# A change to a kernel

A Trainium2 kernel in raw Bass. Each change is traced through the code before it is run; then its result is given, and at the end why.

## The inputs

The reference program's inputs, by name, type and shape:

~~~text
x: float32 [1250, 512]
src: int32 [20000]
dst: int32 [20000]
L0_gnn_W1: float32 [512, 1024]
L0_gnn_b1: float32 [1024]
L0_gnn_W2: float32 [1024, 512]
L0_gnn_b2: float32 [512]
L0_mix_w_qkv: float32 [1536, 512]
L0_mix_w_out: float32 [512, 512]
L0_mix_b_out: float32 [512]
L0_ffn_w_gating: float32 [512, 6]
L0_ffn_gamma: float32 [512]
L0_ffn_w1: float32 [6, 512, 256]
L0_ffn_w2: float32 [6, 256, 512]
~~~

## The kernel

This version passes the check below. Parts that the changes do not touch are left out, as marked.

~~~python
import concourse.bass as bass
from concourse import mybir
from contextlib import ExitStack, contextmanager
class Steps:
    def __init__(self, eng, sem):
        self.eng, self.sem, self.n, self.i, self.per = eng, sem, 0, None, 0
    def mark(self, ins):
        ins.then_inc(self.sem, 1)
        self.n += 1
    def wait(self):
        self.eng.wait_ge(self.sem, self.n if self.i is None else self.i * self.per + self.n)
    def link(self, ins):
        self.mark(ins)
        self.wait()
    @contextmanager
    def loop(self, count, per):
        base = self.n
# ... lines 18 to 23 left out
def gps_layer_kernel(nc, x_d, src_d, dst_d, dstt_d, W1_d, b1_d, W2_d, b2_d, wqkv_d, wout_d, bout_d, wg_d, gamma_d,
                     w1_d, w2_d, out_d, slots_d, yslots_d):
    fp32, fp16, i32, i16 = mybir.dt.float32, mybir.dt.float16, mybir.dt.int32, mybir.dt.int16
    ALU, ACT, AX = mybir.AluOpType, mybir.ActivationFunctionType, mybir.AxisListType
    ds = bass.ds
    N, D = x_d.shape
    H = W1_d.shape[1]
    EX, HE = w1_d.shape[0], w1_d.shape[2]
    B = 125
# ... lines 33 to 38 stand in the diff
    WC = NB * W
    TT = 4
    R = 4
    CH = [(0, 417), (417, 417), (834, 416)]
    P2 = NB // 2
    S6 = 64.0
# ... lines 45 to 50 left out
    BIG = 12582912.0
    EXACT = 2048.0
# ... lines 53 to 55 left out
    base = 16512
    PP = base
    Q = PP + 50048
    RR = Q + 57344
    S = RR + 20480
    T = S + 20480
    WO = T + 20480
    X = WO + 8192
    MI = X + 20480
    at = [MI]
    def sb(name, shape, dt, off):
        return nc.alloc_sbuf_tensor_at(name, shape, dt, offset=off)
    def misc(name, shape, dt):
        n = mybir.dt.size(dt) if hasattr(mybir.dt, "size") else {fp32: 4, i32: 4, fp16: 2, i16: 2}[dt]
        for s in shape[1:]:
            n *= s
        off = at[0]
        at[0] += (n + 31) // 32 * 32
        assert at[0] <= 229368, name
        return sb(name, shape, dt, off)
    xnT = sb("xnT", [128, KC, 2, N], fp16, PP)
    wqkv = sb("wqkv", [128, KC, 2, 3 * D], fp16, PP + 20032)
    Chi = sb("Chi", [B, NB, N], fp16, PP)
    Clo = sb("Clo", [B, NB, N], fp16, PP + 25024)
    oneb = sb("oneb", [B, ET * B], fp16, Q)
# ... lines 81 to 84 left out
    sel = sb("sel", [2 * KC, KC, 128], fp32, Q + 42048)
    rc8 = sb("rc8", [2 * KC, N], fp32, T + 8192)
    W1s = sb("W1s", [128, KC, 2, H], fp16, Q)
# ... lines 88 to 94 stand in the diff
    hThi = sb("hThi", [128, HC, N], fp16, RR)
    xe = sb("xe", [B, NB, 2, D], fp16, RR)
    wqst = sb("wqst", [128, KC, 3 * D], fp32, S)
    kv = sb("kv", [B, 2, 2, 2, D], fp16, S + 24576)
    xnt = sb("xnt", [B, 2, D], fp32, S + 32768)
    xhl = sb("xhl", [B, 2, 2, D], fp16, S + 36864)
    wost = sb("wost", [128, KC, D], fp32, S)
# ... lines 102 to 110 stand in the diff
    ex = sb("ex", [128, 2, 512], fp32, WO)
    kf = sb("kf", [B, 2, D], fp32, WO + 4096)
# ... lines 113 to 115 left out
    xv = sb("xv", [B, NB, D], fp32, X)
    xg = sb("xg", [B, NB, 2, D], fp16, X)
# ... lines 118 to 125 left out
    colb = misc("colb", [B, B], i16)
    idh = misc("idh", [128, 128], fp16)
    idf = misc("idf", [128, 128], fp32)
    onf = misc("onf", [B, 128], fp32)
    onh = misc("onh", [B, 128], fp16)
    zeh = misc("zeh", [B, 128], fp16)
# ... lines 132 to 134 left out
    srb = misc("srb", [B, ET], fp32)
    b64 = misc("b64", [128, HC], fp32)
    bcur = misc("bcur", [128, 2], fp32)
    large = misc("large", [B, 1], fp16)
    dmax = misc("dmax", [B, 1], fp32)
    code = misc("code", [B, NB, EX], fp32)
    tnum = misc("tnum", [B, EX, NB], fp32)
    oh16 = misc("oh16", [B, NB * EX], fp16)
    bia = misc("bia", [B, D], fp32)
# ... lines 144 to 152 left out
    tab = misc("tab", [1, 128], i32)
    flg = misc("flg", [1, 4], i32)
    st = misc("st", [B, NB, 6], fp32)
# ... lines 156 to 161 stand in the diff
    sm = misc("sm", [B, 2, 24], fp32)
    lg = misc("lg", [B, NB, EX], fp32)
# ... lines 164 to 168 left out
    i_de = sb("i_de", [B, ET], i32, PP + 46720 + 1024)
# ... lines 170 to 177 left out
    f_e = sb("f_e", [NW, 8], fp32, E0 + 3200)
    f_tri = sb("f_tri", [NW, NW + 7], fp32, E0 + 3264)
    f_s = sb("f_s", [B, 3, ET], fp32, E0 + 3584)
    rt = sb("rt", [B, 16, NB, EX], fp32, WO)
    bank = [nc.alloc_psum_tensor(f"bank{b}", [128, 512], fp32) for b in range(8)]
# ... lines 183 to 186 left out
    def claim(stage, counts, signalled=True):
        for b, n in counts.items():
            first[stage, b], told[stage, b] = uses[b], signals[b]
            uses[b] += n
            signals[b] += n * signalled
# ... lines 192 to 208 stand in the diff
    claim("l2", {0: P2, 1: P2})
    claim("xmT", {2: P2, 3: P2})
# ... lines 211 to 216 left out
    with ctx:
        def sem(name):
            return ctx.enter_context(nc.semaphore(name))
        full = [sem(f"bank{b}_written") for b in range(8)]
        free = [sem(f"bank{b}_read") for b in range(8)]
        def can_write(pe, stage, b, k=0):
            pe.wait_ge(free[b], first[stage, b] + k)
        def is_full(eng, stage, b, k=0):
            eng.wait_ge(full[b], k + (told[stage, b] + 1))
        def was_read(eng, stage, b, k=0):
            eng.wait_ge(free[b], k + (first[stage, b] + 1))
        x_in = [sem("x_in0"), sem("x_in1")]
        dt_in, de_in, se_in = sem("dst_tiles_in"), sem("dst_in"), sem("src_in")
        wq_in = [sem(f"wqkv_in{c}") for c in range(KC)]
        small_in, wo_in, bia_in = sem("small_in"), sem("wout_in"), sem("bias_in")
# ... lines 232 to 237 stand in the diff
        xn_ready, xhi_ready, xlo_ready = ([sem(f"{n}{u}") for u in range(2)] for n in ("xn", "xn_hi", "xn_lo"))
        wqhi, wqlo = sem("wqkv_hi"), sem("wqkv_lo")
        dsteps, asteps, psteps = sem("vector_step"), sem("scalar_step"), sem("gpsimd_step")
        ranges, counts = sem("tile_ranges"), sem("window_counts")
        kf_ready, khi, klo, vhi = ([sem(f"{n}{u}") for u in range(2)] for n in ("kf", "k_hi", "k_lo", "v_hi"))
        ctx_used = [sem("kv_used0"), sem("kv_used1")]
        onehots = sem("source_onehots")
        eq_free = [sem("exp_q_used0"), sem("exp_q_used1")]
# ... lines 246 to 254 stand in the diff
        h2hi = [sem("h2_hi0"), sem("h2_hi1")]
        gms = sem("gamma_scaled")
# ... lines 257 to 267 left out
        hid_h, hid_l = ([sem(f"{n}{u}") for u in range(2)] for n in ("hid_hi", "hid_lo"))
        y_out = [sem("y_out0"), sem("y_out1")]
        fin, stored = sem("final"), sem("stored")
        block = ctx.enter_context(nc.Block())
# ... lines 272 to 283 stand in the diff
                sp.dma_start(wqst[:, c, :], wq[:, c, :]).then_inc(wq_in[c], 16)
            sp.dma_start(wgs[:, :, :], wg_d.rearrange("(c p) e -> p c e", p=128)).then_inc(small_in, 16)
            sp.dma_start(b1s[:, :], b1_d).then_inc(small_in, 16)
            sp.dma_start(gam[:, :], gamma_d).then_inc(small_in, 16)
            sp.wait_ge(zrow_r, 1)
# ... lines 289 to 324 left out
            for h in range(2):
                sp.wait_ge(fin, 5 * h + 5)
                for a, b in HALVES:
                    sp.dma_start(oh[a:b, 5 * h:5 * h + 5, :], acc[a:b, 5 * h:5 * h + 5, :]).then_inc(stored, 16)
            sp.wait_ge(stored, 64)
# ... lines 330 to 335 stand in the diff
            for t in (onf, onh, tri, mbd, sel):
                pool.memset(t[:, :, :] if t is sel else t[:, :], 1.0).then_inc(cst0, 1)
            pool.memset(f_tri[:, :], 1.0).then_inc(cst0, 1)
            pool.iota(colv[:, :, :], [[B, NB], [-1, W]], base=0, channel_multiplier=0).then_inc(consts, 1)
            pool.iota(posw[:, :], [[W, NW]], base=0, channel_multiplier=0,
                      allow_small_or_imprecise_dtypes=True).then_inc(consts, 1)
# ... lines 342 to 348 stand in the diff
                      allow_small_or_imprecise_dtypes=True).then_inc(consts, 1)
            pool.iota(tix[:, 0:2], [[80, 2]], base=1, channel_multiplier=1,
                      allow_small_or_imprecise_dtypes=True).then_inc(consts, 1)
            pool.iota(tix[:, 2:4], [[-80, 2]], base=256, channel_multiplier=-1,
                      allow_small_or_imprecise_dtypes=True).then_inc(consts, 1)
# ... lines 354 to 365 left out
            pool.affine_select(out=v, in_=v, compare_op=ALU.is_ge, fill=0.0, base=-DH,
                               pattern=[[0, DH]], channel_multiplier=1).then_inc(consts, 1)
            pool.affine_select(out=sel[:, :, :], in_=sel[:, :, :], compare_op=ALU.is_ge, fill=0.0, base=0,
                               pattern=[[128, KC], [1, 128]], channel_multiplier=-DH).then_inc(sel_half, 1)
            pool.wait_ge(sel_half, 1)
            pool.affine_select(out=sel[:, :, :], in_=sel[:, :, :], compare_op=ALU.is_ge, fill=0.0, base=DH - 1,
                               pattern=[[-128, KC], [-1, 128]], channel_multiplier=DH).then_inc(consts, 1)
            b2row = b2_d.rearrange("(a n) -> a n", a=1).to_broadcast([B, D])
# ... lines 374 to 391 stand in the diff
                    o = n * KC * 2 * HE
                    w = w1s[:, o:o + KC * 2 * HE].rearrange("p (c h n) -> p c h n", c=KC, h=2)
# ... lines 394 to 415 left out
        def _(pe):
            for b in range(8):
                pe.sem_inc(full[b], 1)
                pe.sem_inc(free[b], 1)
            for u in range(2):
                pe.sem_inc(ctx_used[u], 1)
            def split_mm(out, lhs, rhs, start, stop, **kw):
# ... lines 423 to 429 stand in the diff
                    pe.wait_ge(xlo_ready[u], k + 2)
                    can_write(pe, "xT", u, k)
# ... lines 432 to 435 left out
                    last.then_inc(full[u], 1)
# ... lines 437 to 450 left out
            def ctx_block(k, u):
# ... lines 452 to 455 left out
                for p in range(KC):
                    cols = slice(128 * p, 128 * p + 128)
                    split_mm(bank[4][:, cols], lambda h: kv[:, u, 1, h, cols], lambda h: kv[:, u, 0, h, cols],
                             False, False, skip_group_check=True)
                    for h in range(2):
# ... lines 461 to 467 stand in the diff
            pe.wait_ge(ranges, 1)
            for n in range(4):
                last = pe.transpose(bank[7][0:NW, 80 * n:80 * n + 80],
# ... lines 471 to 485 stand in the diff
                    can_write(pe, "q", b, k)
                    for c in range(KC):
                        last = split_mm(bank[b][:, 0:n], lambda p: wqkv[:, c, p, ds(k * 256 + u * 128, 128)],
# ... lines 489 to 494 stand in the diff
                          skip_group_check=True).then_inc(full[b], 1)
            q_rows(0, 1)
# ... lines 497 to 499 left out
            for m in range(2):
                pe.wait_ge(eq_free[m], 7)
            for b, (a, m) in enumerate(CH):
                can_write(pe, "heads", b)
                for p in range(KC):
# ... lines 505 to 510 stand in the diff
            pe.wait_ge(cxlo, 1)
            for p in range(KC):
                b = 4 + p % 2
# ... lines 514 to 519 stand in the diff
                        was_read(pe, "heads", n)
                    can_write(pe, "den", b, p // 2)
# ... lines 522 to 528 stand in the diff
                    s0 = pe.value_load(tab[0:1, ds(w, 1)], min_val=0, max_val=NW * ET)
                s1 = pe.value_load(tab[0:1, ds(w + 1, 1)], min_val=0, max_val=NW * ET)
# ... lines 531 to 536 left out
                with pe.Fori(s0, s1) as n:
                    t = ((n - s0) * TT + b0).with_bounds(min_val=0, max_val=ET - TT)
                    pe.wait_ge(keyed, n + 1)
                    ones, dests = oneb[:, ds(t * B, TT * B)], ring[:, ds((n % R) * (TT * WC), TT * WC)]
# ... lines 541 to 545 left out
                pe.matmul(bank[b][0:B, 0:1], zeh[0:B, 0:B], zeh[0:B, 0:1], start=False, stop=True,
                          skip_group_check=True).then_inc(full[b], 1)
                return s1
            def mix(a, k, u):
# ... lines 550 to 559 left out
            with pe.Fori(0, P2) as k:
                s = None
                for j in range(JW):
                    s = window(k, j, s)
                    if j in (1, 3):
# ... lines 565 to 596 stand in the diff
                        can_write(pe, "l1", b, k)
                        cols = ds(k * 256 + u * 128, 128)
                        for s in range(NB - 1):
# ... lines 600 to 605 stand in the diff
                                    pe.matmul(bank[b][:, 0:n], xg[:, s, h, cols], Clo[:, s, a:a + n],
                                              start=False, stop=False)
# ... lines 608 to 610 left out
                        last.then_inc(full[b], 1)
# ... lines 612 to 729 left out
        def _(act):
# ... lines 731 to 747 left out
            def k_block(k, u):
# ... lines 749 to 751 left out
                act.activation(kf[:, u, :], bank[2 * u][0:B, :], ACT.Relu, scale=UN).then_inc(free[2 * u], 1)
                is_full(act, "kv", 2 * u + 1, k)
                act.wait_ge(ctx_used[u], k + 1)
                act.activation(kv[:, u, 1, 0, :], bank[2 * u + 1][0:B, :], ACT.Copy, scale=1.0 / S6)\
                    .then_inc(vhi[u], 1)
                act.wait_ge(kf_ready[u], k + 1)
                act.activation(kv[:, u, 0, 0, :], kf[:, u, :], ACT.Copy, scale=S6).then_inc(khi[u], 1)
# ... lines 759 to 764 stand in the diff
                for m in range(6):
                    (a, n), b = CH[m % 3], SETS[m // 3][m % 3]
                    is_full(act, "q", b, k)
                    act.wait_ge(eq_free[m % 2], k * 3 + (m // 2 + 1))
                    act.activation(ex[:, m % 2, 0:n], bank[b][:, 0:n], ACT.Exp, scale=UN * QS)
                    act.activation(qf[:, ds(k * 2 + m // 3, 1), a:a + n],
                                   bank[b][:, 0:n].rearrange("p (a n) -> p a n", a=1), ACT.Relu, scale=UN * QS)\
                        .then_inc(free[b], 1)
            act.wait_ge(wo_in, 16)
            for u in range(2):
                act.wait_ge(eq_free[u], 7)
            act.activation(wom[:, :, 0, :], wost[:, :, :], ACT.Copy, scale=S6).then_inc(wohi, 1)
            was_read(act, "ctx", 4)
            act.activation(cxs[:, :, 0, :], cxt[:, :, :], ACT.Copy).then_inc(cxhi, 1)
# ... lines 779 to 784 stand in the diff
                    act.activation(qq[:, p, 0, a:a + m], qf[:, p, a:a + m], ACT.Copy).then_inc(qhi, 1)
            with act.Fori(0, P2) as k:
                for j, b in enumerate(WB):
# ... lines 788 to 804 stand in the diff
            with act.Fori(0, 2) as k:
# ... lines 806 to 907 left out
        @block.vector
# ... lines 909 to 917 stand in the diff
                V.mark(last)
# ... lines 919 to 923 left out
            dve.reciprocal(rc[:, :], rc[:, :]).then_inc(rc1, 1)
            dve.wait_ge(rs1, 1)
            V.link(dve.tensor_scalar(rs64[:, :], rs[:, :], S6, None, ALU.mult))
            with dve.Fori(0, P2) as k:
                for u in range(2):
                    i = k * 2 + u
                    dve.wait_ge(xlo_ready[u], k + 1)
                    dve.tensor_scalar(xnt[:, u, :], xv[:, ds(i, 1), :].rearrange("p a n -> p (a n)"),
                                      mv[:, ds(i, 1), 0], rs64[:, ds(i, 1)],
                                      ALU.subtract, ALU.mult).then_inc(xn_ready[u], 1)
                for u in range(2):
                    dve.wait_ge(xhi_ready[u], k + 1)
                    dve.wait_ge(full[u], k + told["xT", u])
                    dve.tensor_tensor(xhl[:, u, 1, :], xnt[:, u, :], xhl[:, u, 0, :], ALU.subtract)\
                        .then_inc(xlo_ready[u], 1)
            for c in range(KC):
# ... lines 940 to 952 stand in the diff
            V.link(dve.tensor_copy(f_dt[:, :, :], i_dt[:, :, :]))
            V.mark(dve.tensor_reduce(f_mm[:, 0, :], f_dt[:, :, :], AX.X, ALU.min))
# ... lines 955 to 957 left out
            for r in range(2):
                V.mark(dve.tensor_scalar(f_in[:, 2, r, :], iow[:, :], f_mm[:, 1, r:r + 1], None, ALU.is_le))
                for q in range(2):
                    V.mark(dve.tensor_scalar(f_in[:, q, r, :], iow[:, :], f_mm[:, 0, r:r + 1],
                                             tix[:, 2 * q + r:2 * q + r + 1], ALU.is_ge, ALU.mult))
# ... lines 963 to 972 stand in the diff
            V.link(dve.tensor_tensor(f_e[:, 3:4], f_e[:, 5:6], f_e[:, 6:7], ALU.min))
            V.link(dve.tensor_tensor(f_e[:, 4:5], f_e[:, 4:5], f_e[:, 3:4], ALU.subtract))
            V.link(dve.tensor_scalar(f_e[:, 4:5], f_e[:, 4:5], 1.0 / TT, 0.5 - 0.5 / TT, ALU.mult, ALU.add))
# ... lines 976 to 984 stand in the diff
                    .then_inc(kf_ready[u], 1)
                dve.wait_ge(vhi[u], k + 1)
                dve.scalar_tensor_tensor(kv[:, u, 1, 1, :], bank[2 * u + 1][0:B, :], 1.0 / S6, kv[:, u, 1, 0, :],
                                         ALU.mult, ALU.subtract).then_inc(free[2 * u + 1], 1)
                dve.wait_ge(khi[u], k + 1)
                dve.scalar_tensor_tensor(kv[:, u, 0, 1, :], kf[:, u, :], S6, kv[:, u, 0, 0, :],
                                         ALU.mult, ALU.subtract).then_inc(klo[u], 1)
# ... lines 992 to 1002 stand in the diff
                last = dve.scalar_tensor_tensor(cxt[:, p, :], bank[4][:, 128 * p:128 * p + 128], CXS, mbd[:, :],
                                                ALU.mult, ALU.mult)
            last.then_inc(free[4], 1)
            V.link(dve.memset(ksum[:, :, :], 0.0))
            for p in range(KC):
# ... lines 1008 to 1013 stand in the diff
                    was_read(dve, "q", b, k)
                    q = qf[:, ds(k * 2 + m // 3, 1), a:a + n].rearrange("p a n -> p (a n)")
                    dve.scalar_tensor_tensor(q, ex[:, m % 2, 0:n], 1.0, q, ALU.min, ALU.add)\
                        .then_inc(eq_free[m % 2], 1)
# ... lines 1018 to 1021 left out
            dve.tensor_tensor(cxs[:, :, 1, :], cxt[:, :, :], cxs[:, :, 0, :], ALU.subtract).then_inc(cxlo, 1)
            for b, (a, m) in enumerate(CH):
# ... lines 1024 to 1029 stand in the diff
                dve.scalar_tensor_tensor(wom[:, p, 1, :], bank[b][:, :], 1.0 / 16, wom[:, p, 0, :],
                                         ALU.mult, ALU.subtract).then_inc(free[b], 1)
            for p in range(KC):
                for n, ((a, m), b) in enumerate(zip(CH, SETS[p % 2])):
                    is_full(dve, "den", b, p // 2)
                    dve.tensor_tensor(qf[:, p, a:a + m], qf[:, p, a:a + m], bank[b][:, 0:m], ALU.mult)\
                        .then_inc(qn_ready, 1)
# ... lines 1037 to 1043 stand in the diff
                w = k * JW + j
                if j == 0:
# ... lines 1046 to 1048 left out
                dve.wait_ge(full[WB[j - 2]], k + (told["win", WB[j - 2]] + (j >= 2)))
# ... lines 1050 to 1052 left out
                with dve.Fori(s0, s1) as n:
                    t = ((n - s0) * TT + b0).with_bounds(min_val=0, max_val=ET - TT)
                    dve.wait_ge(slots_free, n + 1)
                    keys, dests = key[:, ds(t, TT)], ring[:, ds((n % R) * (TT * WC), TT * WC)]
                    for v in range(TT):
                        last = dve.tensor_scalar(dests[:, v * WC:v * WC + WC],
                                                 colw[:, :, :].rearrange("p a n -> p (a n)"),
                                                 keys[:, v:v + 1], negw[:, ds(w, 1)], ALU.subtract, ALU.is_equal)
                    last.then_inc(keyed, 1)
# ... lines 1062 to 1070 stand in the diff
                dve.scalar_tensor_tensor(acc[:, i, :], bank[4 + u][0:B, :].rearrange("p (a n) -> p a n", a=1),
                                         2.0 ** -20, xv[:, i, :], ALU.mult, ALU.add).then_inc(free[4 + u], 1)
            def windows(k, first):
                s = None
                for j in range(JW):
# ... lines 1076 to 1078 left out
                    elif not first:
                        counts_low(k - 1, JW + j - 2)
                    if j == 3:
# ... lines 1082 to 1123 stand in the diff
                is_full(dve, "l1", b, k)
                dve.wait_ge(y_l[m % 2], k * 3 + (m // 2 + 1))
                dve.tensor_tensor(ftmp[:, m % 2, 0:n], bank[b][:, 0:n], dbc[:, a:a + n], ALU.mult)\
                    .then_inc(free[b], 1)
# ... lines 1128 to 1294 left out
~~~

## The check

Each version is built for the chip and then run in the instruction-level simulator with its race detector on. The run must end, and the outputs must be finite and agree with the reference within bounds. A version can fail by a data race, a semaphore race, a deadlock, NaN or inf, wrong values, a read of memory that it has not written, or a refusal by the build. The simulator fills memory that was never written with NaN and refuses most reads of bytes that still belong to an earlier tile.

## Change 1, to the kernel above

~~~diff
--- before.py
+++ after.py
@@ -33,6 +33,7 @@
     NB = N // B
     KC, HC, EC = D // 128, H // 128, HE // 128
     ET = src_d.shape[1]
+    EB = ET // NB
     W = 50
     NW = N // W
     JW = 2 * B // W
@@ -88,7 +89,7 @@
     W2s = sb("W2s", [128, HC, 2, D], fp16, Q + 16384)
     gstage = sb("gstage", [128, 3, 1024], fp32, Q + 32768)
     hTlo = sb("hTlo", [128, HC, N], fp16, Q + 32768)
-    ftmp = sb("ftmp", [128, 2, 512], fp32, Q + 52800)
+    ftmp = sb("ftmp", [128, 2, 512], fp32, WO)
     w1s = sb("w1s", [128, EX * KC * 2 * HE], fp16, Q)
     w2s = sb("w2s", [128, EX * EC * 2 * D], fp16, Q + 24576)
     qf = sb("qf", [128, KC, N], fp32, RR)
@@ -102,9 +103,13 @@
     cxt = sb("cxt", [128, KC, 128], fp32, T)
     cxs = sb("cxs", [128, KC, 2, 128], fp16, T + 2048)
     qq = sb("qq", [128, KC, 2, N], fp16, S)
-    dbc = sb("dbc", [128, N], fp32, RR)
-    diag = sb("diag", [B, NB, B], fp32, S)
-    xgt = sb("xgt", [B, 2, D], fp32, S + 8192)
+    dbc = sb("dbc", [128, N], fp32, Q + 51456)
+    diag = sb("diag", [B, NB, B], fp32, T + 13312)
+    xgt = sb("xgt", [B, 2, D], fp32, Q + 46208)
+    doh = sb("doh", [B, 2, EB * B], fp16, RR)
+    boh = sb("boh", [B, ET, NB], fp16, Q + 46208)
+    drb = sb("drb", [B, ET], fp32, Q + 49408)
+    dbl = sb("dbl", [B, ET], fp32, Q + 50048)
     y1T = sb("y1T", [128, KC, 2, N], fp16, S)
     est = sb("est", [128, 5, 1024], fp32, S)
     acc = sb("acc", [B, NB, D], fp32, T)
@@ -156,6 +161,9 @@
     mv = misc("mv", [B, NB, 2], fp32)
     rs = misc("rs", [B, NB], fp32)
     rs64 = misc("rs64", [B, NB], fp32)
+    rsg = misc("rsg", [B, NB], fp32)
+    degc = misc("degc", [B, NB], fp32)
+    mark = misc("mark", [B, NW], fp32)
     dinv = misc("dinv", [B, NB], fp32)
     dv64 = misc("dv64", [B, NB], fp32)
     rc = misc("rc", [B, NB], fp32)
@@ -192,17 +200,18 @@
     WB = [0, 1, 2, 3, 6]
     SETS = [(0, 1, 2), (3, 6, 7)]
     claim("xT", {0: P2, 1: P2})
-    claim("rng", {7: 1, 6: 1})
+    claim("deg", {6: 1})
+    claim("rng", {7: 2})
     claim("kv", {0: P2, 1: P2, 2: P2, 3: P2})
     claim("ctx", {4: 1, 5: 1})
     claim("q", {b: 2 for s in SETS for b in s})
     claim("heads", {0: 1, 1: 1, 2: 1})
     claim("M", {4: 2, 5: 2})
+    claim("large", {6: 1})
+    claim("dbc", {3: 1, 7: 1, 6: 1})
     claim("den", {b: 2 for s in SETS for b in s})
     claim("win", {b: P2 for b in WB})
     claim("mix", {4: P2, 5: P2})
-    claim("deg", {7: 1, 5: 1})
-    claim("dbc", {0: 1, 1: 1, 2: 1})
     claim("l1", {b: 2 for s in SETS for b in s})
     claim("w1", {b: 4 for s in SETS for b in s})
     claim("w2", {4: P2, 5: P2})
@@ -232,6 +241,7 @@
         g_in = [sem(f"gcn_weight_in{b}") for b in range(3)]
         e_in = [sem(f"expert_in{b}") for b in range(5)]
         consts = sem("constants")
+        consts0 = sem("first_constants")
         cst0, sel_half = sem("constants_cleared"), sem("heads_one_sided")
         bias_added = sem("bias_added")
         rc1, rs1 = sem("var_reciprocal"), sem("rstd")
@@ -246,9 +256,11 @@
         wohi, wolo = sem("wout_hi"), sem("wout_lo")
         cxhi, cxlo = sem("context_hi"), sem("context_lo")
         mhi, qn_ready, qhi = sem("M_hi"), sem("q_scaled"), sem("q_hi")
+        rsg_r = sem("rstd_by_degree")
+        dst_keys = sem("dst_blocks_known")
         looped, keyed, slots_free, chi = sem("window_loops"), sem("tile_keyed"), sem("ring_slots"), sem("counts_hi")
         deg_rc, dinv_r, diag_r, ind_r = (sem(n) for n in ("deg_reciprocal", "dinv", "diag", "large"))
-        xg_t, xg_h, xg_l = ([sem(f"{n}{u}") for u in range(2)] for n in ("xg_t", "xg_hi", "xg_lo"))
+        xg_t, xg_h, xg_l = sem("xg_t"), sem("xg_hi"), sem("xg_lo")
         ghi, glo = sem("gcn_weight_hi"), sem("gcn_weight_lo")
         y_h, y_l = ([sem(f"{n}{u}") for u in range(2)] for n in ("y_hi", "y_lo"))
         h_h, h_l = ([sem(f"{n}{u}") for u in range(2)] for n in ("h_hi", "h_lo"))
@@ -272,12 +284,12 @@
         HALVES = ((0, 112), (112, B))
         @block.sync
         def _(sp):
+            sp.dma_start(i_de[:, :], dst_d).then_inc(de_in, 16)
             xh = x_d.rearrange("(t p) f -> p t f", p=B)
             for h in range(2):
                 for a, b in HALVES:
                     sp.dma_start(xv[a:b, 5 * h:5 * h + 5, :], xh[a:b, 5 * h:5 * h + 5, :]).then_inc(x_in[h], 16)
             sp.dma_start(i_dt[:, :, :], dstt_d.rearrange("(r p) e -> p r e", p=80)).then_inc(dt_in, 16)
-            sp.dma_start(i_de[:, :], dst_d).then_inc(de_in, 16)
             sp.dma_start(i_se[:, :], src_d).then_inc(se_in, 16)
             wq = wqkv_d.rearrange("(c p) n -> p c n", p=128)
             for c in range(KC):
@@ -330,6 +342,11 @@
         @block.gpsimd
         def _(pool):
             S_ = Steps(pool, psteps)
+            pool.iota(colb[:, :], [[1, B]], base=0, channel_multiplier=0).then_inc(consts0, 1)
+            pool.iota(code[:, :, :], [[0, NB], [-1, EX]], base=EX, channel_multiplier=0,
+                      allow_small_or_imprecise_dtypes=True)
+            pool.iota(tnum[:, :, :], [[0, EX], [1, NB]], base=0, channel_multiplier=0,
+                      allow_small_or_imprecise_dtypes=True).then_inc(consts0, 1)
             pool.memset(zrow[:, :], 0.0).then_inc(zrow_r, 1)
             for t in (idh, idf, zeh):
                 pool.memset(t[:, :], 0.0).then_inc(cst0, 1)
@@ -342,7 +359,6 @@
             pool.iota(negp[:, :], [[0, 1]], base=0, channel_multiplier=-1,
                       allow_small_or_imprecise_dtypes=True).then_inc(consts, 1)
             pool.iota(colw[:, :, :], [[N, NB], [1, W]], base=0, channel_multiplier=0).then_inc(consts, 1)
-            pool.iota(colb[:, :], [[1, B]], base=0, channel_multiplier=0).then_inc(consts, 1)
             pool.iota(negw[:, :], [[-W, NW]], base=0, channel_multiplier=0,
                       allow_small_or_imprecise_dtypes=True).then_inc(consts, 1)
             pool.iota(iow[:, :], [[1, NW]], base=0, channel_multiplier=0,
@@ -374,18 +390,23 @@
             borow = bout_d.rearrange("(a n) -> a n", a=1).to_broadcast([B, D])
             pool.dma_start(bia[:, :], b2row).then_inc(bia_in, 16)
             pool.dma_start(bst[:, :], borow).then_inc(bia_in, 16)
-            pool.iota(code[:, :, :], [[0, NB], [-1, EX]], base=EX, channel_multiplier=0,
-                      allow_small_or_imprecise_dtypes=True)
-            pool.iota(tnum[:, :, :], [[0, EX], [1, NB]], base=0, channel_multiplier=0,
-                      allow_small_or_imprecise_dtypes=True).then_inc(consts, 1)
             pool.wait_ge(bia_in, 32)
             S_.link(pool.tensor_tensor(out=bia[:, :], in0=bia[:, :], in1=bst[:, :], op=ALU.add))
-            with pool.Fori(0, P2) as i:
-                for u in range(2):
-                    was_read(pool, "mix", 4 + u, i)
-                    a = acc[:, ds(i * 2 + u, 1), :]
-                    pool.tensor_tensor(out=a, in0=a, in1=bia[:, :].rearrange("p (a n) -> p a n", a=1), op=ALU.add)\
-                        .then_inc(bias_added, 1)
+            pool.wait_ge(rsg_r, 1)
+            for i in range(NB):
+                u, k = i % 2, i // 2
+                was_read(pool, "mix", 4 + u, k)
+                if i > 1:
+                    pool.wait_ge(xg_l, i - 1)
+                pool.tensor_scalar(out=xgt[:, u, :], in0=xv[:, i, :], scalar1=mv[:, i, 0:1], scalar2=rsg[:, i:i + 1],
+                                   op0=ALU.subtract, op1=ALU.mult).then_inc(xg_t, 1)
+                pool.tensor_tensor(out=acc[:, i, :], in0=acc[:, i, :], in1=bia[:, :], op=ALU.add)\
+                    .then_inc(bias_added, 1)
+                pool.wait_ge(xg_t, i + 1)
+                pool.tensor_copy(out=xg[:, i, 0, :], in_=xgt[:, u, :]).then_inc(xg_h, 1)
+                pool.wait_ge(xg_h, i + 1)
+                pool.tensor_tensor(out=xg[:, i, 1, :], in0=xgt[:, u, :], in1=xg[:, i, 0, :], op=ALU.subtract)\
+                    .then_inc(xg_l, 1)
             for n in range(2 * EX):
                 pool.wait_ge(ehi, n + 1)
                 if n < EX:
@@ -423,7 +444,7 @@
                 for n, (a, b) in enumerate(((0, 0), (0, 1), (1, 0))):
                     last = pe.matmul(out, lhs(a), rhs(b), start=start and n == 0, stop=stop and n == 2, **kw)
                 return last
-            pe.wait_ge(consts, 10)
+            pe.wait_ge(consts, 9)
             with pe.Fori(0, P2) as k:
                 for u in range(2):
                     pe.wait_ge(xhi_ready[u], k + 1)
@@ -461,7 +482,17 @@
                         last = pe.matmul(bank[5][:, p:p + 1], kv[:, u, 0, h, cols], onh[:, 0:1],
                                          start=False, stop=False, skip_group_check=True)
                 last.then_inc(ctx_used[u], 1)
-            pe.wait_ge(consts, 16)
+            pe.wait_ge(consts, 15)
+            pe.wait_ge(dst_keys, 1)
+            def degrees(k, u):
+                pe.wait_ge(onehots, k * 2 + (u + 1))
+                for v in range(EB):
+                    pe.matmul(bank[6][0:B, 0:NB], doh[:, u, v * B:v * B + B],
+                              boh[:, ds(k * (2 * EB) + (u * EB + v), 1), :].rearrange("p a n -> p (a n)"),
+                              start=False, stop=False, skip_group_check=True)
+            can_write(pe, "deg", 6)
+            pe.matmul(bank[6][0:B, 0:NB], zeh[0:B, 0:B], zeh[0:B, 0:NB], start=True, stop=False,
+                      skip_group_check=True)
             for b in (4, 5):
                 pe.matmul(bank[b][:, 0:1], zeh[:, :], zeh[:, 0:1], start=True, stop=False, skip_group_check=True)
             kv_block(0, 0)
@@ -471,15 +502,19 @@
                                     f_g[:, n // 2, n % 2, :], idf[0:80, 0:80])
             last.then_inc(full[7], 1)
             pe.wait_ge(counts, 1)
-            pe.matmul(bank[6][0:1, 0:NW + 1], f_e[:, 2:3], f_tri[:, 0:NW + 1], start=True, stop=True)
-            pe.matmul(bank[6][0:1, 64:64 + NW], f_e[:, 3:4], idf[0:NW, 0:NW], start=True, stop=True)\
-                .then_inc(full[6], 1)
+            was_read(pe, "rng", 7, 0)
+            pe.matmul(bank[7][0:1, 0:NW + 1], f_e[:, 2:3], f_tri[:, 0:NW + 1], start=True, stop=True)
+            pe.matmul(bank[7][0:1, 64:64 + NW], f_e[:, 3:4], idf[0:NW, 0:NW], start=True, stop=True)\
+                .then_inc(full[7], 1)
             with pe.Fori(0, P2 - 1) as k:
                 kv_block(k, 1)
+                degrees(k, 0)
                 ctx_block(k, 0)
                 kv_block(k + 1, 0)
+                degrees(k, 1)
                 ctx_block(k, 1)
             kv_block(P2 - 1, 1)
+            degrees(P2 - 1, 0)
             ctx_block(P2 - 1, 0)
             def q_rows(k, u):
                 for (a, n), b in zip(CH, SETS[u]):
@@ -489,6 +524,9 @@
                                         lambda p: xnT[:, c, p, a:a + n], c == 0, c == KC - 1)
                     last.then_inc(full[b], 1)
             q_rows(0, 0)
+            degrees(P2 - 1, 1)
+            pe.matmul(bank[6][0:B, 0:NB], zeh[0:B, 0:B], zeh[0:B, 0:NB], start=False, stop=True,
+                      skip_group_check=True).then_inc(full[6], 1)
             ctx_block(P2 - 1, 1)
             for b in (4, 5):
                 pe.matmul(bank[b][:, 0:1], zeh[:, :], zeh[:, 0:1], start=False, stop=True,
@@ -505,6 +543,9 @@
                     last = pe.matmul(bank[b][0:2 * KC, 0:m], ksum[:, p, :], qf[:, p, a:a + m],
                                      start=(p == 0), stop=(p == KC - 1))
                 last.then_inc(full[b], 1)
+            can_write(pe, "large", 6)
+            pe.wait_ge(ind_r, 1)
+            pe.matmul(bank[6][0:1, 0:1], large[:, 0:1], onh[:, 0:1], start=True, stop=True).then_inc(full[6], 1)
             pe.wait_ge(wohi, 1)
             pe.wait_ge(wolo, 1)
             pe.wait_ge(cxhi, 1)
@@ -514,6 +555,14 @@
                 can_write(pe, "M", b, p // 2)
                 split_mm(bank[b][:, :], lambda h: cxs[:, p, h, :], lambda h: wom[:, p, h, :], True, True)\
                     .then_inc(full[b], 1)
+            pe.wait_ge(diag_r, 1)
+            for i in range(NB):
+                b, o = (3, 7, 6)[i // 4], B * (i % 4)
+                if i % 4 == 0:
+                    can_write(pe, "dbc", b)
+                last = pe.matmul(bank[b][:, o:o + B], onf[:, :], diag[:, i, :], start=True, stop=True)
+                if i % 4 == 3 or i == NB - 1:
+                    last.then_inc(full[b], 1)
             for p in range(KC):
                 for n, ((a, m), b) in enumerate(zip(CH, SETS[p % 2])):
                     if p == 0:
@@ -522,7 +571,7 @@
                     pe.matmul(bank[b][:, 0:m], sel[:, p, :], rc8[:, a:a + m], start=True, stop=True)\
                         .then_inc(full[b], 1)
             pe.wait_ge(onehots, NB)
-            was_read(pe, "rng", 6)
+            was_read(pe, "rng", 7, 1)
             def window(k, j, s0):
                 w, b = k * JW + j, WB[j]
                 if j == 0:
@@ -565,32 +614,9 @@
                         mix(k * 2 + j // 2, k, j // 2)
             for b in WB:
                 was_read(pe, "win", b, P2 - 1)
-            can_write(pe, "deg", 7)
-            def degree(i):
-                for a in range(NB):
-                    for h, C in enumerate((Chi, Clo)):
-                        last = pe.matmul(bank[7][0:B, ds(i, 1)], C[:, a, ds(i * B, B)], onh[:, 0:1],
-                                         start=(a == 0 and h == 0), stop=(a == NB - 1 and h == 1))
-                return last
-            with pe.Fori(0, NB - 1) as i:
-                degree(i)
-            degree(NB - 1).then_inc(full[7], 1)
-            can_write(pe, "deg", 5)
-            pe.wait_ge(ind_r, 1)
-            pe.matmul(bank[5][0:1, 0:1], large[:, 0:1], onh[:, 0:1], start=True, stop=True).then_inc(full[5], 1)
-            pe.wait_ge(diag_r, 1)
-            for i in range(NB):
-                b, o = i // 4, B * (i % 4)
-                if i % 4 == 0:
-                    can_write(pe, "dbc", b)
-                last = pe.matmul(bank[b][:, o:o + B], onf[:, :], diag[:, i, :], start=True, stop=True)
-                if i % 4 == 3 or i == NB - 1:
-                    last.then_inc(full[b], 1)
-            was_read(pe, "deg", 5)
+            was_read(pe, "large", 6)
             some_low = pe.value_load(flg[0:1, 0:1], min_val=0, max_val=1)
-            for u in range(2):
-                pe.wait_ge(xg_h[u], P2)
-                pe.wait_ge(xg_l[u], P2 + 1)
+            pe.wait_ge(xg_l, NB - 1)
             with pe.Fori(0, 2) as k:
                 for u in range(2):
                     for (a, n), b in zip(CH, SETS[u]):
@@ -600,6 +626,7 @@
                             for h in range(2):
                                 pe.matmul(bank[b][:, 0:n], xg[:, s, h, cols], Chi[:, s, a:a + n],
                                           start=(s == 0 and h == 0), stop=False)
+                        pe.wait_ge(xg_l, NB)
                         with pe.If(some_low > 0):
                             for s in range(NB):
                                 for h in range(2):
@@ -759,6 +786,8 @@
             with act.Fori(0, P2) as k:
                 k_block(k, 0)
                 k_block(k, 1)
+            act.wait_ge(deg_rc, 1)
+            act.activation(dinv[:, :], rc[:, :], ACT.Sqrt).then_inc(dinv_r, 1)
             for u in range(2):
                 act.wait_ge(klo[u], P2 + 1)
             with act.Fori(0, 2) as k:
@@ -779,6 +808,10 @@
             for p in range(KC):
                 is_full(act, "M", 4 + p % 2, p // 2)
                 act.activation(wom[:, p, 0, :], bank[4 + p % 2][:, :], ACT.Copy, scale=1.0 / 16).then_inc(mhi, 1)
+            for i, b in enumerate((3, 7, 6)):
+                is_full(act, "dbc", b)
+                m = min(4 * B, N - 4 * B * i)
+                act.activation(dbc[:, 4 * B * i:4 * B * i + m], bank[b][:, 0:m], ACT.Copy).then_inc(free[b], 1)
             for p in range(KC):
                 for n, (a, m) in enumerate(CH):
                     act.wait_ge(qn_ready, 3 * p + n + 1)
@@ -788,17 +821,6 @@
                     is_full(act, "win", b, k)
                     act.activation(Chi[:, :, ds(k * (2 * B) + j * W, W)],
                                    bank[b][0:B, 0:WC].rearrange("p (a n) -> p a n", n=W), ACT.Copy).then_inc(chi, 1)
-            act.wait_ge(deg_rc, 1)
-            act.activation(dinv[:, :], rc[:, :], ACT.Sqrt).then_inc(dinv_r, 1)
-            with act.Fori(0, P2) as k:
-                for u in range(2):
-                    act.wait_ge(xg_t[u], k + 1)
-                    act.activation(xg[:, ds(k * 2 + u, 1), 0, :],
-                                   xgt[:, u, :].rearrange("p (a n) -> p a n", a=1), ACT.Copy).then_inc(xg_h[u], 1)
-            for b in range(3):
-                is_full(act, "dbc", b)
-                m = min(4 * B, N - 4 * B * b)
-                act.activation(dbc[:, 4 * B * b:4 * B * b + m], bank[b][:, 0:m], ACT.Copy).then_inc(free[b], 1)
             for n in range(KC):
                 act.wait_ge(g_in[n % 3], 16 * (n // 3 + 1))
                 act.activation(W1s[:, n, 0, :], gstage[:, n % 3, :], ACT.Copy, scale=S6).then_inc(ghi, 1)
@@ -909,9 +931,18 @@
         def _(dve):
             V = Steps(dve, dsteps)
             dve.sem_inc(slots_free, R)
-            for s in (xlo_ready, klo, eq_free, xg_l, y_l, h_l, hid_l):
+            for s in (xlo_ready, klo, eq_free, y_l, h_l, hid_l):
                 for u in range(2):
                     dve.sem_inc(s[u], 1)
+            dve.wait_ge(consts0, 2)
+            dve.wait_ge(de_in, 16)
+            V.link(dve.tensor_copy(f_s[:, 2, :], i_de[:, :]))
+            V.link(dve.tensor_scalar(dbl[:, :], f_s[:, 2, :], 1.0 / B, -0.5 + 0.5 / B, ALU.mult, ALU.add))
+            V.link(dve.tensor_scalar(dbl[:, :], dbl[:, :], BIG, BIG, ALU.add, ALU.subtract))
+            V.mark(dve.scalar_tensor_tensor(drb[:, :], dbl[:, :], -float(B), f_s[:, 2, :], ALU.mult, ALU.add))
+            dve.tensor_tensor(boh[:, :, :], dbl[:, :].rearrange("p (t n) -> p t n", n=1).to_broadcast([B, ET, NB]),
+                              tnum[:, 0, :].rearrange("p (t n) -> p t n", t=1).to_broadcast([B, ET, NB]),
+                              ALU.is_equal).then_inc(dst_keys, 1)
             for i in range(NB):
                 dve.wait_ge(x_in[i // 5], 32)
                 last = dve.bn_stats(st[:, i, :], xv[:, i, :])
@@ -940,13 +971,11 @@
                 dve.wait_ge(wqhi, c + 1)
                 dve.scalar_tensor_tensor(wqkv[:, c, 1, :], wqst[:, c, :], S6, wqkv[:, c, 0, :],
                                          ALU.mult, ALU.subtract).then_inc(wqlo, 1)
-            dve.wait_ge(consts, 12)
+            dve.wait_ge(consts, 15)
             dve.wait_ge(se_in, 16)
-            dve.wait_ge(de_in, 16)
             V.link(dve.tensor_copy(f_s[:, 0, :], i_se[:, :]))
             V.link(dve.tensor_scalar(f_s[:, 1, :], f_s[:, 0, :], 1.0 / B, -0.5 + 0.5 / B, ALU.mult, ALU.add))
             V.link(dve.tensor_scalar(f_s[:, 1, :], f_s[:, 1, :], BIG, BIG, ALU.add, ALU.subtract))
-            V.link(dve.tensor_copy(f_s[:, 2, :], i_de[:, :]))
             V.mark(dve.scalar_tensor_tensor(srb[:, :], f_s[:, 1, :], -float(B), f_s[:, 0, :], ALU.mult, ALU.add))
             V.link(dve.scalar_tensor_tensor(key[:, :], f_s[:, 1, :], float(N), f_s[:, 2, :], ALU.mult, ALU.add))
             dve.wait_ge(dt_in, 16)
@@ -963,10 +992,10 @@
             V.wait()
             dve.tensor_tensor(f_g[:, 0, :, :], f_in[:, 0, :, :], f_in[:, 2, :, :], ALU.mult)
             dve.tensor_tensor(f_g[:, 1, :, :], f_in[:, 1, :, :], f_in[:, 2, :, :], ALU.mult).then_inc(ranges, 1)
-            is_full(dve, "rng", 7)
+            is_full(dve, "rng", 7, 0)
             dve.tensor_reduce(f_e[:, 0:2], bank[7][0:NW, 0:320].rearrange("p (q n) -> p q n", q=2), AX.X, ALU.max)\
                 .then_inc(free[7], 1)
-            was_read(dve, "rng", 7)
+            was_read(dve, "rng", 7, 0)
             V.mark(dve.tensor_scalar(f_e[:, 4:5], f_e[:, 0:1], 1.0, None, ALU.max))
             V.link(dve.tensor_scalar(f_e[:, 5:6], f_e[:, 1:2], -1.0, 256.0, ALU.mult, ALU.add))
             V.link(dve.tensor_scalar(f_e[:, 6:7], f_e[:, 4:5], 1.0, None, ALU.subtract))
@@ -976,9 +1005,9 @@
             V.link(dve.tensor_scalar(f_e[:, 2:3], f_e[:, 4:5], BIG, BIG, ALU.add, ALU.subtract))
             V.link(dve.tensor_scalar(f_e[:, 5:6], f_e[:, 2:3], -float(TT), float(ET), ALU.mult, ALU.add))
             dve.tensor_tensor(f_e[:, 3:4], f_e[:, 3:4], f_e[:, 5:6], ALU.min).then_inc(counts, 1)
-            is_full(dve, "rng", 6)
-            dve.tensor_copy(tab[0:1, 0:NW + 1], bank[6][0:1, 0:NW + 1])
-            dve.tensor_copy(tab[0:1, 64:64 + NW], bank[6][0:1, 64:64 + NW]).then_inc(free[6], 1)
+            is_full(dve, "rng", 7, 1)
+            dve.tensor_copy(tab[0:1, 0:NW + 1], bank[7][0:1, 0:NW + 1])
+            dve.tensor_copy(tab[0:1, 64:64 + NW], bank[7][0:1, 64:64 + NW]).then_inc(free[7], 1)
             def k_low(k, u):
                 was_read(dve, "kv", 2 * u, k)
                 dve.scalar_tensor_tensor(kf[:, u, :], ex[0:B, u, :], 1.0, kf[:, u, :], ALU.min, ALU.add)\
@@ -992,11 +1021,21 @@
             with dve.Fori(0, P2) as k:
                 for u in range(2):
                     k_low(k, u)
-                    for s in range(ET // NB):
-                        t = k * (2 * ET // NB) + (u * (ET // NB) + s)
-                        last = dve.tensor_scalar(oneb[:, ds(t * B, B)], colb[:, :], srb[:, ds(t, 1)], None,
+                    dve.wait_ge(ctx_used[u], k + 1)
+                    first_tile = k * (2 * EB) + u * EB
+                    ones = oneb[:, ds(first_tile * B, EB * B)]
+                    rows, dests = srb[:, ds(first_tile, EB)], drb[:, ds(first_tile, EB)]
+                    for v in range(EB):
+                        dve.tensor_scalar(ones[:, v * B:v * B + B], colb[:, :], rows[:, v:v + 1], None, ALU.is_equal)
+                        last = dve.tensor_scalar(doh[:, u, v * B:v * B + B], colb[:, :], dests[:, v:v + 1], None,
                                                  ALU.is_equal)
                     last.then_inc(onehots, 1)
+            is_full(dve, "deg", 6)
+            dve.tensor_scalar(degc[:, :], bank[6][0:B, 0:NB], 1.0, None, ALU.add).then_inc(free[6], 1)
+            was_read(dve, "deg", 6)
+            dve.reciprocal(rc[:, :], degc[:, :]).then_inc(deg_rc, 1)
+            V.link(dve.tensor_reduce(dmax[:, :], degc[:, :], AX.X, ALU.max))
+            dve.tensor_scalar(large[:, :], dmax[:, :], EXACT, None, ALU.is_gt).then_inc(ind_r, 1)
             is_full(dve, "ctx", 4)
             is_full(dve, "ctx", 5)
             for p in range(KC):
@@ -1008,6 +1047,12 @@
                 last = dve.tensor_scalar(ksum[:, p, 2 * p:2 * p + 2], mbd[:, 0:128:DH], bank[5][:, p:p + 1], BDS,
                                          ALU.mult, ALU.mult)
             last.then_inc(free[5], 1)
+            dve.wait_ge(dinv_r, 1)
+            for i in range(NB):
+                last = dve.tensor_scalar(diag[:, i, :], idf[0:B, 0:B], dinv[:, i:i + 1], None, ALU.mult)
+            last.then_inc(diag_r, 1)
+            V.mark(dve.tensor_scalar(dv64[:, :], dinv[:, :], 1.0 / S6, None, ALU.mult))
+            dve.tensor_tensor(rsg[:, :], rs64[:, :], dinv[:, :], ALU.mult).then_inc(rsg_r, 1)
             with dve.Fori(0, 2) as k:
                 for m in range(6):
                     (a, n), b = CH[m % 3], SETS[m // 3][m % 3]
@@ -1024,6 +1069,8 @@
                 is_full(dve, "heads", b)
                 V.link(dve.tensor_scalar(rc8[:, a:a + m], bank[b][0:2 * KC, 0:m], 1e-8 / (N * 1024.0), None, ALU.add))
                 dve.reciprocal(rc8[:, a:a + m], rc8[:, a:a + m]).then_inc(free[b], 1)
+            is_full(dve, "large", 6)
+            dve.tensor_scalar(flg[0:1, 0:1], bank[6][0:1, 0:1], 0.0, None, ALU.is_gt).then_inc(free[6], 1)
             for p in range(KC):
                 b = 4 + p % 2
                 dve.wait_ge(mhi, p + 1)
@@ -1037,7 +1084,7 @@
                     dve.wait_ge(qhi, 3 * p + n + 1)
                     dve.tensor_tensor(qq[:, p, 1, a:a + m], qf[:, p, a:a + m], qq[:, p, 0, a:a + m], ALU.subtract)\
                         .then_inc(free[b], 1)
-            was_read(dve, "rng", 6)
+            was_read(dve, "rng", 7, 1)
             dve.wait_ge(cleared, 16)
             was_read(dve, "den", 7, 1)
             def window(k, j, s0):
@@ -1062,9 +1109,12 @@
                 return s1
             def counts_low(k, j):
                 cols = ds(k * (2 * B) + j * W, W)
+                with dve.If(some_low > 0):
+                    dve.wait_ge(chi, k * JW + (j + 1))
+                    dve.tensor_tensor(Clo[:, :, cols], bank[WB[j]][0:B, 0:WC].rearrange("p (a n) -> p a n", n=W),
+                                      Chi[:, :, cols], ALU.subtract)
                 dve.wait_ge(chi, k * JW + (j + 1))
-                dve.tensor_tensor(Clo[:, :, cols], bank[WB[j]][0:B, 0:WC].rearrange("p (a n) -> p a n", n=W),
-                                  Chi[:, :, cols], ALU.subtract).then_inc(free[WB[j]], 1)
+                dve.tensor_copy(mark[:, ds(k * JW + j, 1)], bank[WB[j]][0:B, 0:1]).then_inc(free[WB[j]], 1)
             def mixed(k, u):
                 is_full(dve, "mix", 4 + u, k)
                 i = ds(k * 2 + u, 1)
@@ -1082,42 +1132,19 @@
                         mixed(k, 0)
                     if j == 0 and not first:
                         mixed(k - 1, 1)
+            was_read(dve, "large", 6)
+            some_low = dve.value_load(flg[0:1, 0:1], min_val=0, max_val=1)
             windows(0, True)
             with dve.Fori(0, P2 - 1) as k:
                 windows(k + 1, False)
             counts_low(P2 - 1, JW - 2)
             counts_low(P2 - 1, JW - 1)
             mixed(P2 - 1, 1)
-            is_full(dve, "deg", 7)
-            dve.reciprocal(rc[:, :], bank[7][0:B, 0:NB]).then_inc(deg_rc, 1)
-            dve.tensor_reduce(dmax[:, :], bank[7][0:B, 0:NB], AX.X, ALU.max).then_inc(free[7], 1)
-            was_read(dve, "deg", 7)
-            dve.tensor_scalar(large[:, :], dmax[:, :], EXACT, None, ALU.is_gt).then_inc(ind_r, 1)
-            dve.wait_ge(dinv_r, 1)
-            for i in range(NB):
-                last = dve.tensor_scalar(diag[:, i, :], idf[0:B, 0:B], dinv[:, i:i + 1], None, ALU.mult)
-            last.then_inc(diag_r, 1)
-            V.mark(dve.tensor_scalar(dv64[:, :], dinv[:, :], 1.0 / S6, None, ALU.mult))
-            V.link(dve.tensor_tensor(rs64[:, :], rs64[:, :], dinv[:, :], ALU.mult))
-            is_full(dve, "deg", 5)
-            dve.tensor_scalar(flg[0:1, 0:1], bank[5][0:1, 0:1], 0.0, None, ALU.is_gt).then_inc(free[5], 1)
-            with dve.Fori(0, P2) as k:
-                for u in range(2):
-                    i = k * 2 + u
-                    dve.wait_ge(xg_l[u], k + 1)
-                    dve.tensor_scalar(xgt[:, u, :], xv[:, ds(i, 1), :].rearrange("p a n -> p (a n)"),
-                                      mv[:, ds(i, 1), 0], rs64[:, ds(i, 1)],
-                                      ALU.subtract, ALU.mult).then_inc(xg_t[u], 1)
-                for u in range(2):
-                    dve.wait_ge(xg_h[u], k + 1)
-                    dve.tensor_tensor(xg[:, ds(k * 2 + u, 1), 1, :].rearrange("p a n -> p (a n)"), xgt[:, u, :],
-                                      xg[:, ds(k * 2 + u, 1), 0, :].rearrange("p a n -> p (a n)"), ALU.subtract)\
-                        .then_inc(xg_l[u], 1)
             for n in range(KC):
                 dve.wait_ge(ghi, n + 1)
                 dve.scalar_tensor_tensor(W1s[:, n, 1, :], gstage[:, n % 3, :], S6, W1s[:, n, 0, :],
                                          ALU.mult, ALU.subtract).then_inc(glo, 1)
-            for b in range(3):
+            for b in (3, 7, 6):
                 was_read(dve, "dbc", b)
             def y_full(k, m):
                 (a, n), b = CH[m % 3], SETS[m // 3][m % 3]
~~~

### Trace

1. Hunks in order.
- `EB = ET // NB`. N = 1250 (from `CH`), NB = 10, P2 = 5, JW = 5, NW = 25. ET = 160 (two rows of 80), so EB = 16. D = 512, H = 1024.
- `ftmp` moves to WO, `dbc` to Q+51456, `diag` to T+13312, `xgt` to Q+46208. New: `doh` (RR), `boh`, `drb`, `dbl`.
- New misc tiles `rsg`, `degc`, `mark`.
- Claims: `deg` {6}, `rng` {7: 2}, `large` {6}, `dbc` {3, 7, 6}.
- New semaphores `consts0`, `rsg_r`, `dst_keys`; `xg_*` become single.
- SP loads `i_de` first.
- Pool: `colb`, `code`, `tnum` first; pool builds `xg`.
- PE: `consts` 9/15, `degrees` into bank 6, `rng` second use in bank 7, `large` and `dbc` earlier, `xg_l` waits.
- ACT: Sqrt and `dbc` copies earlier.
- DVE: `dbl`/`drb`/`boh`, `doh`, `degc`, `diag`, `rsg`, `flg` earlier, conditional `Clo`, `mark`.

2. `consts`. Old printed order: colv 1, posw 2, negp 3, colw 4, colb 5, negw 6, iow 7, tix 8 and 9. Removing `colb` shifts later marks by one, matching 10→9 and 16→15. Removing `tnum` takes only the final mark. Whether `sel` was mark 16 rests on lines 354 to 365, left out. `consts0` reaches 2 from `colb` and `tnum`, and DVE waits for 2 before reading either.

3. Bytes in Q. `oneb` 0..40000, `sel` 42048..44096, `gstage` 32768..45056, `boh` 46208..49408, `drb` ..50048, `dbl` ..50688, `dbc` 51456..56456, under 57344. `xgt` 46208..50304 covers `boh`, `drb`, part of `dbl`. Can pool write `xgt` while PE reads `boh`? Pool first runs `pool.wait_ge(rsg_r, 1)`; `rsg` follows `dinv_r`, `deg_rc`, `is_full(dve, "deg", 6)`, which the closing matmul signals after all `degrees`. Closed. `hTlo` (32768..52768) covers `xgt` and 1312 bytes of `dbc`; its writers are left out, and the printed `dbc` reads are in stage `l1`, claimed before `w1`. Lines 81 to 84 (`ring` among them) are left out.

4. `doh` at RR, 8000 bytes, under `qf`. PE issues `q_rows(0, 0)` before `degrees(4, 1)`: can ACT write `qf` over `doh` early? ACT now runs `act.wait_ge(deg_rc, 1)` ahead of its q loop, so no `qf` write precedes the last degree matmul. Slot reuse: `dve.wait_ge(ctx_used[u], k + 1)`, start value 1. k = 0 passes. k = 1 needs `ctx_block(0, u)`, issued after `degrees(0, u)`; k = 4 needs value 5 from `ctx_block(3, u)`. The Trainium skill, "TensorE: Matmul & The Clock Gate", states that matmuls start and end in program order, so that increment covers the `doh` reads.

5. Liveness of the kv phase. `degrees(k, u)` waits `onehots` ≥ 2k+u+1: 1 at (0,0), 6 at (2,1), 10 at (4,1). DVE gives each after `k_low(k, u)`, which needs `kv_block(k, u)`, issued earlier on PE each time. `q_rows(0, 0)` needs the kv frees of banks 0, 1, 2, which depend on no later PE work. Then `full[6]` → `degc` → `deg_rc` → Sqrt → `dinv_r`. `ctx_block(4, 1)` needs `klo[1]`, already given. No cycle appears.

6. Bank 6 group. The `zeh` matmul with `start=True` writes zeros to `[0:125, 0:10]`; 160 matmuls add; `boh` index runs 0..159 (k = 4, u = 1, v = 15: 128+31). No other printed `start=True` touches bank 6 inside the group, since `rng` left for bank 7. There `was_read(pe, "rng", 7, 0)` orders the two matmuls after DVE's reduce. Values: `dbl` = round((d−62)/125) = d // 125, `drb` = d − 125·`dbl`; the product counts edges per destination, and `degc` adds 1.0. That the old counts held a self loop rests on left-out window lines.

7. Claim order against issue order. Bank 6: deg (DVE frees), q×2 (ACT), large (DVE), dbc (ACT), den×2. Bank 3: kv, q×2, dbc, den. Bank 7: rng×2, q×2, dbc, den. PE issues heads, large, M, dbc, den; DVE serves heads, large, M, den; ACT serves M, dbc, `qq`. Each free follows an `is_full` on the same use, so increments from two engines are chained. PE maps i//4 to (3, 7, 6) and ACT copies the same triple to columns 0, 500, 1000 (m = 500, 500, 250). They agree.

8. `diag` T+13312..18312 clears `rc8` (ends 13192) and `kv` (T+4096..12288). It covers `xnt` and `xhl`, whose readers precede the kv matmuls that DVE has waited on. `acc` overwrites it in `mixed` after `is_full(dve, "mix", ...)`, later on PE than the `dbc` matmuls. `ftmp` at WO is written after `is_full(dve, "l1", ...)`, behind every `mix` matmul and the `ex`/`kf` uses.

9. Pool loop. `xg[:, i]` shares bytes with `xv[:, i]`. `was_read(pool, "mix", 4 + u, k)` follows DVE's read of `xv[:, i]` and write of `acc[:, i]`. `xg_t` ≥ i+1 orders the pool's own `xv` read before the copy; `xg_h` ≥ i+1 orders the copy before the subtract. At i = 2, `xg_l` ≥ 1 frees `xgt[:, 0]`; at i = 9, ≥ 8 frees slot 1. All operands are SBUF. `bias_added` still totals 10. PE waits `xg_l` ≥ 9 for s = 0..8, and ≥ 10 before the `If` and the last block.

10. DVE neighbours. `boh` reads `dbl` after a `V.link`; `drb` is marked and later links pass it. `degc` is read after `was_read(dve, "deg", 6)`, `dmax` is linked, `flg` is loaded after `was_read(dve, "large", 6)`, and `some_low` is bound before `windows` runs. `rc` is rewritten after `rs1`. In `counts_low`, `chi` is awaited on both paths before the bank read, so ACT is off the bank; `mark` index peaks at 24 of 25. The `Clo` write carries no increment of its own and relies on the `mark` copy behind it; the Trainium skill, "PSUM — Partial Sum Buffer", calls the VectorE queue strict FIFO. That write runs only when a degree exceeds 2048; the mean is 16.

11. Removed blocks. `can_write(pe, "deg", ...)`, `ind_r`, `diag_r`, `dinv_r` waits all reappear. `rs64` is no longer scaled; its printed later reader now uses `rsg`. ACT's `W1s` writes over `oneb` still follow `is_full(act, "win", b, 4)`. Misc grows by 256 bytes; the total cannot be formed.

12. Weighing. No printed line yields a certain fault. Possible ones sit in left-out lines: the place of `ring`, the `consts` total, SP's waits. The riskiest new access is `doh` under `qf`, closed by `act.wait_ge(deg_rc, 1)`. The version is expected to pass.

Verdict before the run: it passes the check (chance of passing: 72 in 100).

### Result

The version passed the check.

## Why change 1 passed

A near version failed with a data race:

~~~text
RaceCondition: Single-core race (core 0)
WRITE(mark_138) without proper synchronization with prior op WRITE(mark_138) which is DVE instruction #574, but this WRITE is only synchronized with DVE instructions through #569.
Prior Instruction I-6135 : DVE TensorCopy wait:S[counts_hi]>=1 out=[dt.float32@mark_138_set:[[1, 125], [1, 1]]] in=[dt.float32@bank0_set:[[512, 125], [1, 1]]]  update:S[bank0_read]++1
Current Instruction I-6231 : DVE TensorCopy wait:S[counts_hi]>=2 out=[dt.float32@mark_138_set:[[1, 125], [1, 1]]] in=[dt.float32@bank1_set:[[512, 125], [1, 1]]]  update:S[bank1_read]++1
~~~

From that version to this one:

~~~diff
--- before.py
+++ after.py
@@ -164,5 +164,5 @@
     rsg = misc("rsg", [B, NB], fp32)
     degc = misc("degc", [B, NB], fp32)
-    mark = misc("mark", [B, 1], fp32)
+    mark = misc("mark", [B, NW], fp32)
     dinv = misc("dinv", [B, NB], fp32)
     dv64 = misc("dv64", [B, NB], fp32)
@@ -1115,5 +1115,5 @@
                                       Chi[:, :, cols], ALU.subtract)
                 dve.wait_ge(chi, k * JW + (j + 1))
-                dve.tensor_copy(mark[:, :], bank[WB[j]][0:B, 0:1]).then_inc(free[WB[j]], 1)
+                dve.tensor_copy(mark[:, ds(k * JW + j, 1)], bank[WB[j]][0:B, 0:1]).then_inc(free[WB[j]], 1)
             def mixed(k, u):
                 is_full(dve, "mix", 4 + u, k)
~~~

The weakest place was the new dummy write in `counts_low`. With the `Clo` subtract now under `dve.If(some_low > 0)`, the release of `free[WB[j]]` rides on a `tensor_copy` into `mark`. The old kernel carried that increment on the `Clo` write, whose `cols` differ per window. The near version had `mark` as `[B, 1]` and wrote `mark[:, :]` every time. Its message names two such copies: I-6135 (`counts_hi>=1`, bank0) and I-6231 (`counts_hi>=2`, bank1), the calls for k = 0 with j = 0 and j = 1. The second waits only on `chi`, an ACT count, and was synchronized with DVE only through #569, while the first write is #574.

The deciding rule comes from the message: two VectorE writes to the same bytes need a wait or an explicit drain between them, even though one engine issues both. The Trainium skill, "VectorE: DVE Perf Modes", reports the same-engine hazard for read-after-write and does not say it for write-after-write. No printed line reads `mark`, so harm on a chip is unlikely (not run).

`mark[:, ds(k * JW + j, 1)]` on `[B, NW]` closes it: indices 0 to 24, each column written once. The other tight overlap, `doh` under `qf`, is held by `act.wait_ge(deg_rc, 1)`.

The trace in hindsight. Steps 3 to 9 closed most of the overlaps that they name, and the bank orders. Step 10 checked `mark` only for bounds ("peaks at 24 of 25") and never asked whether two copies hit one column, which is the risk the near version exposes; step 12 named `doh` instead. Steps 2, 3, 5 and 6 rested partly on left-out lines, and step 2 skipped DVE's wait going from 12 to 15. The pass settles, for the simulator, the `consts` totals, the place of `ring`, the self loop and SP's waits. The `Clo` branch was likely not taken, so its write was likely not run.

To carry over. When a change adds a dummy write only to carry a semaphore increment in a loop, check that each trip writes its own bytes or waits for the previous write. The race detector does not accept VectorE's queue order for two writes to the same bytes; the accumulating matmuls of `degrees`, which write one bank region with no wait on each other, pass.
